# A change to a kernel

A Trainium2 kernel in raw Bass. Each change is traced through the code before it is run; then its result is given, and at the end why.

## The inputs

From the reference program:

~~~python
kernel_name = 'mk_xattn_ffn_d2_seqx_r8_46f43a'
~~~

The reference program's inputs, by name, type and shape:

~~~text
x: float32 [16, 256, 128]
ctx_1024: float32 [16, 1601, 128]
itok_BxS_0_7: int32 [16, 256]
itok_BxS_0_4092: int32 [16, 256]
L0_xattn_Wqj: float32 [128, 128]
L0_xattn_Wkj: float32 [128, 128]
L0_xattn_Wvj: float32 [128, 128]
L0_xattn_Wqi: float32 [128, 128]
L0_xattn_Wki: float32 [128, 128]
L0_xattn_Wvi: float32 [128, 128]
L0_xattn_Wout: float32 [128, 128]
L0_xattn_gain: float32 []
L0_xattn_council_weights: float32 [2]
L0_ffn_Wg: float32 [8, 128]
L0_ffn_bg: float32 [8]
L0_ffn_bias: float32 [8]
L0_ffn_W1: float32 [8, 512, 128]
L0_ffn_b1: float32 [8, 512]
L0_ffn_W2: float32 [8, 128, 512]
L0_ffn_b2: float32 [8, 128]
L0_ffn_Ws1: float32 [512, 128]
L0_ffn_bs1: float32 [512]
L0_ffn_Ws2: float32 [128, 512]
L0_ffn_bs2: float32 [128]
L1_xattn_Wq: float32 [128, 128]
L1_xattn_bq: float32 [128]
L1_xattn_Wk: float32 [128, 128]
L1_xattn_bk: float32 [128]
L1_xattn_Wv: float32 [128, 128]
L1_xattn_bv: float32 [128]
L1_xattn_Wo: float32 [128, 128]
L1_xattn_bo: float32 [128]
L1_ffn_Wm: float32 [128, 128]
L1_ffn_bm: float32 [128]
L1_ffn_expert_emb: float32 [16, 16]
L1_ffn_W1: float32 [16, 16, 64]
L1_ffn_b1: float32 [16, 64]
L1_ffn_W2: float32 [16, 64, 16]
L1_ffn_b2: float32 [16, 16]
L1_ffn_Wo: float32 [128, 128]
L1_ffn_bo: float32 [128]
~~~

## The kernel

This version passes the check below. Parts that the changes do not touch are left out, as marked.

~~~python
from contextlib import ExitStack
import numpy as np
import concourse.bass as bass
from concourse import mybir
F32 = mybir.dt.float32
F32R = mybir.dt.float32r
I32 = mybir.dt.int32
ALU = mybir.AluOpType
ACT = mybir.ActivationFunctionType
AX = mybir.AxisListType.X
P = 128
BATCH, SEQ, D = 16, 256, 128
CTX = 1601
TOKENS = BATCH * SEQ
TILES = TOKENS // P
BT = 4
# ... lines 17 to 25 left out
HEADS, DK = 16, 8
HG = 4
GROUPS = HEADS // HG
KT = -(-CTX // P)
CTXP = KT * P
QT = SEQ // P
SCORE_SCALE1 = 1.0 / float(np.sqrt(DK))
KCH = [(i, min(512, CTX - i)) for i in range(0, CTX, 512)]
# ... lines 34 to 36 left out
class Chain:
    def __init__(self, eng, sem):
        self.eng, self.sem, self.base, self.n = eng, sem, 0, 0
    def mark(self, ins):
        ins.then_inc(self.sem, 1)
        self.n += 1
        return ins
    def settle(self):
        self.eng.wait_ge(self.sem, self.base + self.n)
    def step(self, ins):
        self.mark(ins)
        self.settle()
        return ins
    def at(self, base):
        self.base, self.n = base, 0
def wait(eng, sem, value):
    if isinstance(value, int) and value <= 0:
        return
    eng.wait_ge(sem, value)
# ... lines 56 to 63 left out
        x_sb = top.enter_context(nc.sbuf_tensor("x_sb", [P, TILES, D], F32))
        ident = top.enter_context(nc.sbuf_tensor("ident", [P, P], F32))
# ... lines 66 to 76 left out
        def sb(name, shape):
            return ctx.enter_context(nc.sbuf_tensor(f"{tag}_{name}", shape, F32))
# ... lines 79 to 87 left out
    def take(self, nc, x_sb, t):
        nc.vector.bn_stats(self.stats[:, bass.ds(t, 1), :].rearrange("p a s -> p (a s)"),
                           x_sb[:, bass.ds(t, 1), :].rearrange("p a d -> p (a d)")).then_inc(self.taken, 1)
# ... lines 91 to 116 left out
        def sb(name, shape, dt=F32):
            return ctx.enter_context(nc.sbuf_tensor("A_" + name, shape, dt))
        def ps(name, shape):
            return ctx.enter_context(nc.psum_tensor("A_" + name, shape, F32))
        def sem(name):
            return ctx.enter_context(nc.semaphore("A_" + name))
        DOTS = BT * 2 * WIN
        wq = sb("wq", [P, 2, D])
        wk = sb("wk", [P, 2, D])
        wv = sb("wv", [P, 2, D])
# ... lines 127 to 142 left out
        xt = sb("xt", [P, 2, BT, P])
# ... lines 144 to 146 left out
        probs = sb("probs", [P, 2, WIN, TILES])
# ... lines 148 to 323 left out
                def add_to_stream(k, parity):
                    dve.wait_ge(s_o, k + 1)
                    to = x_sb[:, k * BT:(k + 1) * BT, :]
                    V.tensor_tensor(to, to, ps_o[parity][:], ALU.add).then_inc(s_x1, 1)
                    dve.wait_ge(s_x1, k + 1)
                    for t in range(k * BT, (k + 1) * BT):
                        norm_after.take(nc, x_sb, t)
# ... lines 331 to 406 left out
        def sb(name, shape):
            return ctx.enter_context(nc.sbuf_tensor("B_" + name, shape, F32))
        self.io = io
# ... lines 410 to 418 left out
        self.all = 16 * 7
    def start(self, sp):
        io, s_w = self.io, self.s_w
        for to, name in ((self.w_gate[:], "WgT"), (self.b_up[:], "b_up"), (self.b_down[:], "b_down"),
                         (self.w_up[:], "w_up")):
# ... lines 424 to 428 left out
def expert_layer(nc, io, x_sb, ident, norm, norm_after, loads, loads_after):
    with ExitStack() as ctx:
        def sb(name, shape, dt=F32):
            return ctx.enter_context(nc.sbuf_tensor("B_" + name, shape, dt))
        def ps(name, shape):
            return ctx.enter_context(nc.psum_tensor("B_" + name, shape, F32))
        def sem(name):
            return ctx.enter_context(nc.semaphore("B_" + name))
# ... lines 437 to 442 left out
        xt = sb("xt", [P, BT, P])
# ... lines 444 to 479 left out
        with nc.Block() as block:
# ... lines 481 to 579 left out
            def _(pool):
                for e in range(GROUPS0):
                    pool.wait_ge(s_w_hi, e + 1)
                    nc.gpsimd.tensor_tensor(w_up_lo[:, e, :], w_up[:, e, :], w_up_hi[:, e, :].bitcast(F32),
                                            ALU.subtract).then_inc(s_w_lo, 1)
            @block.vector
            def _(dve):
# ... lines 587 to 594 left out
                def normalize(k, parity):
                    wait(dve, s_tr, k - 1)
                    for i in range(BT):
                        norm.apply(nc, x_sb, k * BT + i, xn[:, parity, i, :]).then_inc(s_xn, 1)
                def scores(k):
                    dve.wait_ge(s_logit, k + 1)
                    chain.at(setup + STEPS * k)
                    for i in range(2):
                        src = ps_g[:, 0:BT * EXPERTS0].rearrange("p (i e) -> p i e", i=BT) if i == 0 else score[:]
                        ins = V.tensor_tensor(score[:], src, b_gate[:, i:i + 1, :].to_broadcast([P, BT, EXPERTS0]),
                                              ALU.add)
                        chain.step(ins) if i == 0 else ins.then_inc(s_z, 1)
                def gates(k, parity):
# ... lines 608 to 620 left out
                    V.tensor_tensor(gate[:, parity, :, 0:EXPERTS0], chosen[:, 0], score[:], ALU.mult).then_inc(s_gate, 1)
                    assert chain.n == STEPS - 1, chain.n
                    dve.wait_ge(s_gate, k + 1)
                STEPS = 1 + 5 * 2 + 1 + 1
                def split_inputs(k, parity):
                    dve.wait_ge(s_xt, k + 1)
                    V.tensor_copy(xt_hi[:, parity], xt[:]).then_inc(s_xt_hi, 1)
                    dve.wait_ge(s_xt_hi, k + 1)
                    V.tensor_tensor(xt_lo[:, parity], xt[:], xt_hi[:, parity].bitcast(F32),
                                    ALU.subtract).then_inc(s_parts, 1)
                def sums(k, parity, last, turn):
                    gates(k, parity)
                    for e in range(GROUPS0):
# ... lines 634 to 636 left out
                        if e == EXPERTS0:
                            V.tensor_tensor(acc[:], acc[:], ps_e[e % 2][:], ALU.add).then_inc(s_acc, BT)
                            dve.wait_ge(s_acc, BT * GROUPS0 * (k + 1))
                            to = x_sb[:, bass.ds(k * BT, BT), :]
                            V.tensor_tensor(to, to, acc[:], ALU.add).then_inc(s_x2, 1)
# ... lines 642 to 645 left out
                        for i in range(BT):
# ... lines 647 to 649 left out
                            else:
                                ins = V.scalar_tensor_tensor(acc[:, i, :], ps_e[e % 2][:, i, :], g, acc[:, i, :],
# ... lines 652 to 665 left out
class HeadAttentionLoads:
    def __init__(self, ctx, nc, io):
        def sb(name, shape):
            return ctx.enter_context(nc.sbuf_tensor("C_" + name, shape, F32))
        self.io = io
        self.weights = [sb(name, shape) for name, shape in (
# ... lines 672 to 688 stand in the diff
        for p in range(2):
            sp.dma_start(self.ctx_t[:, p, :], io["ctx_t"][p]).then_inc(self.s_ctx[p], 16)
def head_attention(nc, io, x_sb, ident, norm, norm_after, loads):
    EXP_LIMIT = 60.0
    PAIRS_KT = (KT - 1) // 2
    SPAN = 2 * PAIRS_KT + 1
    STEPS = 2 * SPAN
    UNITS = 2 * STEPS
    SRING = 3
# ... lines 698 to 703 stand in the diff
        def ps(name, shape):
            return ctx.enter_context(nc.psum_tensor("C_" + name, shape, F32))
# ... lines 706 to 721 stand in the diff
        xt = sb("xt", [P, QT, P])
        q_t = sb("q_t", [P, SEQ])
        q_hi = sb("q_hi", [P, SEQ], F32R)
        q_lo = sb("q_lo", [P, SEQ], F32R)
        q_bound = sb("q_bound", [P, SEQ])
# ... lines 727 to 734 stand in the diff
        den_t = sb("den_t", [P, GROUPS, SEQ])
# ... lines 736 to 742 stand in the diff
        s_q_split = sem("s_q_split")
        s_placed = [sem(f"s_placed{i}") for i in range(2)]
        s_xn = sem("s_xn")
        s_job = sem("s_job")
        s_job_done = sem("s_job_done")
        s_score = sem("s_score")
        s_exp = sem("s_exp")
        s_av = sem("s_av")
        s_o_read = sem("s_o_read")
# ... lines 752 to 784 stand in the diff
                return [(2 * pair, 2 * s), (2 * pair, 2 * s + 1)]
            if s == PAIRS_KT:
                return [(2 * pair, KT - 1), (2 * pair + 1, KT - 1)]
# ... lines 788 to 791 left out
        def bank_before(parity, n):
            at = n - 1
            while (bank(parity, at) if at >= 0 else bank(1 - parity, UNITS + at)) != bank(parity, n):
                at -= 1
# ... lines 796 to 812 stand in the diff
                    if not sums and parity == 0:
                        sp.wait_ge(s_blank, 1)
                    for g in range(GROUPS):
                        for product, part in enumerate((k_hi, k_hi, k_lo)):
                            sp.dma_start(keys[product::4, parity, g, 0:CTX].bitcast(F32),
                                         part[32 * g:32 * g + 32, 0:CTX].bitcast(F32)).then_inc(s_placed[parity], 16)
                    sp.wait_ge(s_q_split, p + 1)
                    for g in range(GROUPS):
                        for product, part in enumerate((q_hi, q_lo, q_hi)):
                            sp.dma_start(queries[product::4, parity, g, :].bitcast(F32),
# ... lines 823 to 845 stand in the diff
                def job(p, parity, turn, n, kind, arg):
                    wait(pe, s_job_done, NJ * p + n)
                    if kind == "turn":
                        pe.wait_ge(s_xn, QT * (p + 1))
# ... lines 850 to 897 stand in the diff
                    for i, (g, kt) in enumerate(cells(step)):
                        for j in range(HG):
                            rows = slice(32 * j, 32 * j + 32)
# ... lines 901 to 905 left out
                def weigh(k, parity, step):
                    pe.wait_ge(s_exp, UNITS * k + 2 * step + 2)
                    if step % SPAN == 0:
                        wait(pe, s_o_read, 2 * k + step // SPAN)
                    for i, (g, kt) in enumerate(cells(step)):
                        for j in range(HG):
                            m = T.matmul(ps_o[32 * j:32 * j + 2 * DK, g % 2, :], values[:, parity, kt, g * HG + j, :],
                                         probs[:, slot(parity, 2 * step + j // 2), j % 2, i, :],
                                         start=(kt == (0 if g % 2 == 0 else KT - 1)),
# ... lines 915 to 937 stand in the diff
                        if n >= LAG:
                            weigh(k, parity, n - LAG)
# ... lines 940 to 949 stand in the diff
                for n, (kind, arg) in enumerate(FIRST_JOBS[:BEFORE_SCORES]):
                    if kind == "turn":
                        pe.wait_ge(s_const, 2)
                    job(0, 0, 0, n, kind, arg)
                maxima(0, 0, 0, BEFORE_SCORES)
# ... lines 955 to 961 stand in the diff
                def exps(k, parity, last, turn):
                    for n in range(UNITS):
                        act.wait_ge(s_score, UNITS * k + n + 1)
                        wait(act, s_av, STEPS * k + (n - PRING) // 2 + 1)
# ... lines 966 to 968 left out
            @block.gpsimd
            def _(pool):
                G = nc.gpsimd
# ... lines 972 to 977 stand in the diff
                chain.step(G.memset(values[:, :, 0:KT - 1].rearrange("p a k h v -> p a (k h v)"), 1.0))
                chain.step(G.memset(values[:, :, KT - 1].rearrange("p a h v -> p a (h v)"), 0.0))
# ... lines 980 to 985 stand in the diff
                V = nc.vector
                rows = CTX - (KT - 1) * P
                chain.mark(V.memset(ps_o[:], 0.0))
                chain.mark(V.memset(den_t[:], 1.0))
                chain.mark(V.memset(ones[:], 1.0))
                def job(p, parity, turn, n, kind, arg):
                    first = isinstance(p, int) and p == 0
                    if kind == "turn":
                        for i in range(QT):
                            norm.apply(nc, x_sb, QT * p + i, xn[:, i, :]).then_inc(s_xn, 1)
                    dve.wait_ge(s_job, NJ * p + n + 1)
                    done = None
                    if kind == "turn":
                        done = V.tensor_copy(xt[:].rearrange("p i t -> p (i t)"), ps_p[:, 0:SEQ])
                    elif kind == "query":
                        chain.step(V.tensor_scalar(q_t[:], ps_p[:, 0:SEQ], bqk[:, 0:1], None, ALU.add))
                        chain.mark(V.tensor_copy(q_hi[:], q_t[:]))
                        chain.step(V.scalar_tensor_tensor(q_bound[:], q_t[:], -1.0, q_t[:], ALU.mult, ALU.max))
# ... lines 1004 to 1031 stand in the diff
                            bv[0:r, :].rearrange("p (h d) -> p h d", h=HEADS).unsqueeze(1).to_broadcast([r, n_kt, HEADS, DK]),
                            ALU.add)
                    elif kind == "bound":
                        chain.step(V.tensor_reduce(over[0:HEADS, 0:1], ps_p[0:HEADS, 0:SEQ], AX, ALU.max))
                        done = V.tensor_scalar(over[0:HEADS, 1:2], over[0:HEADS, 0:1], EXP_LIMIT / SCORE_SCALE1, None, ALU.is_gt)
                    else:
# ... lines 1038 to 1091 stand in the diff
                        if n in TAKE_AT:
                            if TAKE_AT[n] == 0:
# ... lines 1094 to 1128 stand in the diff
            return ctx.enter_context(nc.sbuf_tensor("D_" + name, shape, dt))
        def ps(name, shape):
            return ctx.enter_context(nc.psum_tensor("D_" + name, shape, F32))
        def sem(name):
            return ctx.enter_context(nc.semaphore("D_" + name))
        HG1 = H1 // 2
        EG = 2
# ... lines 1136 to 1144 left out
        part = sb("part", [P, 1])
# ... lines 1146 to 1149 left out
        bo = sb("bo", [P, D])
# ... lines 1151 to 1154 left out
        xt = sb("xt", [P, BLOCK])
# ... lines 1156 to 1172 left out
        ps_p = ps("ps_p", [P, BLOCK])
# ... lines 1174 to 1181 left out
        s_job_done = sem("s_job_done")
# ... lines 1183 to 1190 left out
        s_place = sem("s_place")
# ... lines 1192 to 1212 left out
        def jobs(last):
            at = {**GATES, **({} if last else PREPARE)}
            return {u: (n, at[u]) for n, u in enumerate(sorted(at))}
        def jobs_before(k):
            return NPREP + (NPREP + NGATE) * k
        with nc.Block() as block:
# ... lines 1219 to 1377 left out
            def _(dve):
# ... lines 1379 to 1452 left out
                def gating(k, parity, v):
                    dve.wait_ge(s_down, QUADS * k + v + 1)
                    if v % EG == 0:
                        wait(dve, s_wo, HP * k + v // EG - 1)
                        to = gated[:, v // EG % 2]
                    else:
                        wait(dve, s_gated, HP * k + v // EG)
                        to = gated1[:]
                    V.scalar_tensor_tensor(to, ps_e[:], b_down[:, v % EG:v % EG + 1], gate[:, v % 2],
                                           ALU.add, ALU.mult).then_inc(s_read, 1)
                def add_to_stream(k):
                    dve.wait_ge(s_wo, HP * (k + 1))
                    to = x_sb[:, bass.ds(BT * k, BT), :]
                    V.tensor_tensor(to, to, ps_o[:], ALU.add).then_inc(s_dve_x, 1)
                def experts(k, parity, last, turn):
                    first = isinstance(k, int) and k == 0
                    at = jobs(last)
# ... lines 1470 to 1497 left out
                for n, u in enumerate(sorted(PREPARE)):
# ... lines 1499 to 1507 left out
                    if n == 2:
# ... lines 1509 to 1513 left out
                        V.scalar_tensor_tensor(both, both.bitcast(F32), part[:], flat, ALU.mult,
                                               ALU.add).then_inc(s_const, 1)
# ... lines 1516 to 1523 left out
    io = {n: nc.dram_tensor(n + "_dram", a.shape, mybir.dt.from_np(a.dtype), kind="ExternalInput").ap()
          for n, a in arrays.items()}
# ... lines 1526 to 1529 left out
def lay_out(inputs):
# ... lines 1531 to 1544 left out
    def get(name):
        return np.asarray(inputs[name])
# ... lines 1547 to 1557 left out
        a["L1_xattn_" + n] = c(get("L1_xattn_" + n))
    a["L1_xattn_bqk"] = c(np.stack([get("L1_xattn_bq"), get("L1_xattn_bk")], axis=1))
    a["L1_xattn_bv"], a["L1_xattn_bo"] = c(get("L1_xattn_bv")), c(get("L1_xattn_bo"))
# ... lines 1561 to 1575 stand in the diff
    a["L1_ffn_Wm"], a["L1_ffn_bm"] = c(get("L1_ffn_Wm")), c(get("L1_ffn_bm")[:, None])
    emb, emb_bd = get("L1_ffn_expert_emb"), blank((H1, HD1, H1, E1), f)
    w1, w_up = get("L1_ffn_W1").reshape(PAIRS, 2, HD1, I1), blank((2, 4, HD1, 2, PAIRS, 2, I1), f)
# ... lines 1579 to 1588 left out
        for product in range(4):
# ... lines 1590 to 1603 left out
~~~

## The check

Each version is built for the chip and then run in the instruction-level simulator with its race detector on. The run must end, and the outputs must be finite and agree with the reference within bounds. A version can fail by a data race, a semaphore race, a deadlock, NaN or inf, wrong values, a read of memory that it has not written, or a refusal by the build. The simulator fills memory that was never written with NaN and refuses most reads of bytes that still belong to an earlier tile.

## Change 1, to the kernel above

~~~diff
--- before.py
+++ after.py
@@ -672,17 +672,15 @@
             ("wq", [P, D]), ("wk", [P, D]), ("wv", [P, D]), ("wo", [P, GROUPS, D]), ("bqk", [P, 2]), ("bv", [P, D]),
             ("bo", [P, D]))]
         self.head_sum = sb("head_sum", [P, HEADS])
-        self.place_m = sb("place_m", [HEADS, GROUPS, P])
         self.ctx_t = sb("ctx_t", [P, 2, CTX])
         self.s_w = ctx.enter_context(nc.semaphore("C_s_w"))
-        self.all = 16 * 9
+        self.all = 16 * 8
         self.s_ctx = [ctx.enter_context(nc.semaphore(f"C_s_ctx{i}")) for i in range(2)]
     def start(self, sp):
         io, s_w = self.io, self.s_w
         wq, wk, wv, wo, bqk, bv, bo = self.weights
         for to, name in ((wq, "L1_xattn_Wq"), (wk, "L1_xattn_Wk"), (wv, "L1_xattn_Wv"), (wo, "L1_xattn_Wo_strips"),
-                         (bqk, "L1_xattn_bqk"), (self.head_sum, "head_sum"),
-                         (self.place_m, "place_m")):
+                         (bqk, "L1_xattn_bqk"), (self.head_sum, "head_sum")):
             sp.dma_start(to[:], io[name]).then_inc(s_w, 16)
         for to, name in ((bv, "bv"), (bo, "bo")):
             sp.dma_start(to[:], io["L1_xattn_" + name].partition_broadcast(P)).then_inc(s_w, 16)
@@ -698,6 +696,9 @@
     PRING = 8
     LAG = 2
     PLACE_DMAS = 2 * 3 * GROUPS + 1
+    KEY_AT = [(i, min(256, CTX - i)) for i in range(0, CTX, 256)]
+    TOP_CHUNKS = 4
+    TOP_STEP = (CTX - 512) // (TOP_CHUNKS - 1)
     with ExitStack() as ctx:
         def sb(name, shape, dt=F32):
             return ctx.enter_context(nc.sbuf_tensor("C_" + name, shape, dt))
@@ -706,16 +707,16 @@
         def sem(name):
             return ctx.enter_context(nc.semaphore("C_" + name))
         wq, wk, wv, wo, bqk, bv, bo = loads.weights
-        head_sum, place_m, ctx_t = loads.head_sum, loads.place_m, loads.ctx_t
+        head_sum, ctx_t = loads.head_sum, loads.ctx_t
         s_w, W_ALL, s_ctx = loads.s_w, loads.all, loads.s_ctx
         ones = sb("ones", [P, 1])
         blank = sb("blank", [32, GROUPS * SEQ], F32R)
-        place_m_r = sb("place_m_r", [HEADS, GROUPS, P], F32R)
-        place_r = sb("place_r", [P, 2, GROUPS, P], F32R)
+        stage = sb("stage", [P, HG, P], F32R)
         k_t = sb("k_t", [P, CTX])
         k_hi = sb("k_hi", [P, CTX], F32R)
         k_lo = sb("k_lo", [P, CTX], F32R)
         ends = sb("ends", [P, 4])
+        ends_part = sb("ends_part", [P, 2, len(KEY_AT)])
         keys = sb("keys", [P, 2, GROUPS, CTXP], F32R)
         values = sb("values", [P, 2, KT, HEADS, 2 * DK])
         xn = sb("xn", [P, QT, D])
@@ -727,8 +728,9 @@
         queries = sb("queries", [P, 2, GROUPS, SEQ], F32R)
         over = sb("over", [P, 2])
         flag = sb("flag", [1, 2], I32)
-        top_part = sb("top_part", [P, QT, HEADS, len(KCH)])
-        top_m = sb("top_m", [P, QT, HEADS])
+        top_part = sb("top_part", [P, GROUPS * QT * TOP_CHUNKS, HG])
+        top_m = sb("top_m", [P, GROUPS, QT, HG])
+        top_q = sb("top_q", [P, QT, HEADS])
         minus_m = sb("minus_m", [HEADS, SEQ], F32R)
         probs = sb("probs", [P, PRING, 2, 2, SEQ])
         o_t = sb("o_t", [P, 2, GROUPS, SEQ])
@@ -736,7 +738,9 @@
         ps_s = [ps(f"ps_s{i}", [P, 2, 2, SEQ]) for i in range(SRING)]
         ps_o = ps("ps_o", [P, 2, SEQ])
         ps_p = ps("ps_p", [P, 512])
-        s_place = sem("s_place")
+        s_zero = sem("s_zero")
+        s_minus = sem("s_minus")
+        s_lowered = [sem(f"s_lowered{i}") for i in range(2)]
         s_const = sem("s_const")
         s_blank = sem("s_blank")
         s_split = sem("s_split")
@@ -752,33 +756,33 @@
         s_den = sem("s_den")
         s_fin = sem("s_fin")
         s_fin_read = sem("s_fin_read")
+        s_fin_added = sem("s_fin_added")
+        s_inverted = sem("s_inverted")
+        s_divided = sem("s_divided")
         s_top = sem("s_top")
         s_top_read = sem("s_top_read")
         s_dve = sem("s_dve")
         s_pool = sem("s_pool")
-        s_dve_fin = sem("s_dve_fin")
+        s_stage = sem("s_stage")
         s_seen_pe = sem("s_seen_pe")
         s_seen_dve = sem("s_seen_dve")
-        JOBS = ([("key", i) for i in range(len(KCH))] + [("turn", 0), ("query", 0)]
-                + [("value", i) for i in range(0, KT, 4)] + [("bound", 0), ("count", 0)])
+        VALUES = range(0, KT, 2)
+        JOBS = ([("key", i) for i in range(len(KEY_AT))] + [("turn", 0), ("query", 0), ("bound", 0), ("count", 0)]
+                + [("value", i) for i in VALUES])
         FIRST_JOBS = sorted(JOBS, key=lambda job: (job[0] == "value"))
         BEFORE_SCORES = [kind for kind, _ in FIRST_JOBS].index("value")
         NJ = len(JOBS)
-        JOB_AT = dict(zip((3, 4, 5, 6, 11, 12, 13, 14, 15, 16, 19, 22), range(NJ)))
+        JOB_AT = {u: n for n, u in enumerate((*range(7), *range(8, 15), *range(19, 23)))}
         assert len(JOB_AT) == NJ
-        FIN_AT = {17: 0, 20: 1, 23: 2}
+        FIN_AT = {15: 0, 16: 1, 17: 2, 18: 3}
+        INVERT_AT = {10: 0, 11: 1, 12: 2, 13: 3}
+        ADD_AT = 19
+        FIN_AFTER = sum(1 for u in JOB_AT if u < min(FIN_AT))
         TAKE_AT = {LAG: 1, SPAN + LAG: 0}
-        MAXIMA_AT = STEPS - 2
-        TOPS = HEADS * QT * len(KCH)
-        TOP_FILLS = TOPS + 1 + GROUPS
-        TOP_READS = TOPS + 2 + GROUPS
-        def top_rounds():
-            n = 0
-            for h in range(HEADS):
-                for qt in range(QT):
-                    for i, (at, width) in enumerate(KCH):
-                        yield n, h, qt, i, at, width
-                        n += 1
+        MAXIMA_AT = 22
+        TOP_TURNS = GROUPS * QT
+        TOPS = TOP_TURNS * TOP_CHUNKS * HG
+        TOP_READS = TOPS + 3
         def cells(step):
             pair, s = divmod(step, SPAN)
             if s < PAIRS_KT:
@@ -796,17 +800,21 @@
             return at
         def slot(parity, n):
             return (n + parity * (UNITS % PRING)) % PRING
+        keys_flat = keys[:].rearrange("p a g c -> p (a g c)")
+        queries_flat = queries[:].rearrange("p a g q -> p (a g q)")
+        def key_at(parity, g, i):
+            return parity * GROUPS * CTXP + g * CTXP + i * TOP_STEP
+        def query_at(parity, turned):
+            return parity * GROUPS * SEQ + turned * P
         with nc.Block() as block:
             @block.sync
             def _(sp):
-                sp.dma_start(probs[:, 0].rearrange("p h k q -> p (h k q)"),
-                             io["place"].rearrange("p a g r -> p (a g r)")).then_inc(s_place, 16)
                 def move_sums(b, parity):
                     sp.wait_ge(s_o_read, 2 * (b + 1))
                     for j in range(HG):
                         sp.dma_start(den_t[32 * j:32 * j + DK, :, :],
                                      o_t[32 * j + DK:32 * j + 2 * DK, parity, :, :]).then_inc(s_den, 16)
-                def place(p, parity, load, sums=True):
+                def place(p, parity, turn, load, sums=True):
                     if sums:
                         move_sums(p - 2, parity)
                     sp.wait_ge(s_split, p + 1)
@@ -823,23 +831,30 @@
                                          part[32 * g:32 * g + 32, :].bitcast(F32)).then_inc(s_placed[parity], 16)
                     sp.dma_start(queries[3::4, parity, :, :].rearrange("p g q -> p (g q)").bitcast(F32),
                                  blank[:].bitcast(F32)).then_inc(s_placed[parity], 16)
+                    sp.wait_ge(s_placed[parity], 16 * PLACE_DMAS * (turn + 1))
+                    sp.wait_ge(s_minus, p + 1)
+                    for g in range(GROUPS):
+                        sp.dma_start(queries[3::32, parity, g, :].bitcast(F32),
+                                     minus_m[HG * g:HG * g + HG, :].bitcast(F32)).then_inc(s_lowered[parity], 16)
                     if load:
                         sp.wait_ge(s_job_done, NJ * (p + 1))
                         sp.dma_start(ctx_t[:, parity, :], io["ctx_t"][bass.ds(p + 2, 1)].rearrange(
                             "b p c -> p (b c)")).then_inc(s_ctx[parity], 16)
-                place(0, 0, True, False)
-                place(1, 1, True, False)
+                place(0, 0, 0, True, False)
+                place(1, 1, 0, True, False)
                 with sp.Fori(1, BATCH // 2 - 1) as i:
-                    place(2 * i, 0, True)
-                    place(2 * i + 1, 1, True)
-                place(BATCH - 2, 0, False)
-                place(BATCH - 1, 1, False)
+                    place(2 * i, 0, i, True)
+                    place(2 * i + 1, 1, i, True)
+                place(BATCH - 2, 0, BATCH // 2 - 1, False)
+                place(BATCH - 1, 1, BATCH // 2 - 1, False)
                 move_sums(BATCH - 2, 0)
                 move_sums(BATCH - 1, 1)
             def loaded(eng, parity, turn):
                 eng.wait_ge(s_ctx[parity], 16 * (turn + 1))
             def placed(eng, parity, turn):
                 eng.wait_ge(s_placed[parity], 16 * PLACE_DMAS * (turn + 1))
+            def lowered(eng, parity, turn):
+                eng.wait_ge(s_lowered[parity], 16 * GROUPS * (turn + 1))
             @block.tensor
             def _(pe):
                 T = nc.tensor
@@ -850,48 +865,50 @@
                         for i in range(QT):
                             m = T.transpose(ps_p[:, i * P:(i + 1) * P], xn[:, i, :], ident[:])
                     elif kind == "query":
-                        m = T.matmul(ps_p[:, 0:SEQ], wq[:], xt[:].rearrange("p i t -> p (i t)"), start=True, stop=True)
+                        for j in range(HG):
+                            cols = slice(32 * j, 32 * j + 32)
+                            m = T.matmul(ps_p[cols, 0:SEQ], wq[:, cols], xt[:].rearrange("p i t -> p (i t)"),
+                                         start=True, stop=True)
                     elif kind == "key":
                         if arg == 0:
                             loaded(pe, parity, turn)
-                        at, width = KCH[arg]
-                        m = T.matmul(ps_p[:, 0:width], wk[:], ctx_t[:, parity, at:at + width], start=True, stop=True)
+                        at, width = KEY_AT[arg]
+                        for j in range(HG):
+                            cols = slice(32 * j, 32 * j + 32)
+                            m = T.matmul(ps_p[cols, 0:width], wk[:, cols], ctx_t[:, parity, at:at + width],
+                                         start=True, stop=True)
                     elif kind == "value":
-                        for kt in range(arg, min(arg + 4, KT)):
+                        for kt in range(arg, min(arg + 2, KT)):
                             rows = min(P, CTX - kt * P)
-                            m = T.matmul(ps_p[0:rows, (kt - arg) * D:(kt - arg + 1) * D],
-                                         ctx_t[:, parity, kt * P:kt * P + rows], wv[:], start=True, stop=True)
+                            for r in range(0, rows, 32):
+                                to = min(r + 32, rows)
+                                m = T.matmul(ps_p[r:to, (kt - arg) * D:(kt - arg + 1) * D],
+                                             ctx_t[:, parity, kt * P + r:kt * P + to], wv[:], start=True, stop=True)
                     elif kind == "bound":
                         m = T.matmul(ps_p[0:HEADS, 0:SEQ], head_sum[:], q_bound[:], start=True, stop=True)
                     else:
                         m = T.matmul(ps_p[0:1, 0:1], over[:, 1:2], ones[:], start=True, stop=True)
                     m.then_inc(s_job, 1)
+                pe.sem_inc(s_top, 1)
                 def maxima(p, parity, turn, prepared=NJ):
                     pe.wait_ge(s_job_done, NJ * p + prepared)
                     pe.sem_inc(s_seen_pe, 1)
                     wide = pe.value_load(flag[0:1, parity:parity + 1], min_val=0, max_val=HEADS)
                     with pe.If(wide > 0):
-                        placed(pe, parity, turn)
-                        for n, h, qt, i, at, width in top_rounds():
-                            wait(pe, s_top_read, TOP_READS * p + n)
-                            g, j = divmod(h, HG)
-                            rows = slice(32 * j, 32 * j + 32)
-                            T.matmul(ps_p[:, 0:width + width % 2],
-                                     queries[rows, parity, g, qt * P:(qt + 1) * P],
-                                     keys[rows, parity, g, at:at + width + width % 2],
-                                     start=True, stop=True).then_inc(s_top, 1)
-                        pe.wait_ge(s_top_read, TOP_READS * p + TOPS + 1)
+                        with pe.Fori(0, TOP_TURNS) as turned:
+                            pe.wait_ge(s_stage, HG * (TOP_TURNS * p + turned + 1))
+                            with pe.Fori(0, TOP_CHUNKS) as i:
+                                for j in range(HG):
+                                    pe.wait_ge(s_top_read, TOP_READS * p + HG * (TOP_CHUNKS * turned + i) + j + 1)
+                                    T.matmul(ps_p[:, 0:512], stage[:, j, :],
+                                             keys_flat[:, bass.ds(key_at(parity, turned // QT, i), 512)],
+                                             start=True, stop=True).then_inc(s_top, 1)
+                        pe.wait_ge(s_top_read, TOP_READS * p + TOPS + 3)
                         for qt in range(QT):
-                            m = T.transpose(ps_p[0:HEADS, qt * P:(qt + 1) * P], top_m[:, qt, :], ident[:])
+                            m = T.transpose(ps_p[0:HEADS, qt * P:(qt + 1) * P], top_q[:, qt, :], ident[:])
                         m.then_inc(s_top, 1)
-                        for g in range(GROUPS):
-                            pe.wait_ge(s_top_read, TOP_READS * p + TOPS + 2 + g)
-                            T.matmul(ps_p[:, 0:SEQ], place_r[:, 0, g, :], q_hi[:], start=True, stop=False)
-                            T.matmul(ps_p[:, 0:SEQ], place_r[:, 1, g, :], q_lo[:], start=False, stop=False)
-                            T.matmul(ps_p[:, 0:SEQ], place_m_r[:, g, :], minus_m[:], start=False,
-                                     stop=True).then_inc(s_top, 1)
                     with pe.Else():
-                        pe.sem_inc(s_top, TOP_FILLS)
+                        pe.sem_inc(s_top, TOPS + 1)
                 def scores(k, parity, step):
                     before = max(bank_before(parity, 2 * step + i) for i in range(2))
                     wait(pe, s_exp, UNITS * k + before + 1)
@@ -915,23 +932,30 @@
                                          stop=(kt == (KT - 1 if g % 2 == 0 else KT - 2)))
                     m.then_inc(s_av, 1)
                     return m
-                def finish(b, parity, jobs_before):
-                    pe.wait_ge(s_fin_read, 3 * b + 2)
-                    pe.wait_ge(s_job_done, jobs_before)
-                    for qt in range(QT):
-                        for g in range(GROUPS):
-                            m = T.matmul(ps_p[:, qt * D:(qt + 1) * D], o_t[:, parity, g, qt * P:(qt + 1) * P],
+                def finish(b, parity, jobs_before, piece):
+                    if piece < 2:
+                        pe.wait_ge(s_divided, 2 * b + piece + 1)
+                    if piece == 0:
+                        pe.wait_ge(s_job_done, jobs_before)
+                    qt, half = divmod(piece, 2)
+                    for g in (2 * half, 2 * half + 1):
+                        for j in range(HG):
+                            cols = slice(32 * j, 32 * j + 32)
+                            m = T.matmul(ps_p[cols, qt * D:(qt + 1) * D],
+                                         o_t[:, parity, g, qt * P + 32 * j:qt * P + 32 * j + 32],
                                          wo[:, g, :], start=(g == 0), stop=(g == GROUPS - 1))
-                    m.then_inc(s_fin, 1)
+                    if piece == 3:
+                        m.then_inc(s_fin, 1)
                 def attend(k, parity, last, turn):
                     first = isinstance(k, int) and k == 0
                     for n in range(STEPS):
                         if n == 0:
                             pe.wait_ge(s_job_done, BEFORE_SCORES if first else NJ * (k + 1))
-                            pe.wait_ge(s_top_read, TOP_READS * (k + 1))
+                            pe.wait_ge(s_top_read, TOP_READS * (k + 1) + 1)
                             placed(pe, parity, turn)
+                            lowered(pe, parity, turn)
                         scores(k, parity, n)
-                        if first and n == LAG - 1:
+                        if first and n == 0:
                             for v in range(BEFORE_SCORES, NJ):
                                 job(0, 0, 0, v, *FIRST_JOBS[v])
                             pe.wait_ge(s_job_done, NJ)
@@ -940,10 +964,11 @@
                         elif not first:
                             weigh(k - 1, 1 - parity, STEPS - LAG + n)
                         if n in JOB_AT and not last:
+                            if n == ADD_AT and not first:
+                                pe.wait_ge(s_fin_read, k)
                             job(k + 1, 1 - parity, turn + parity, JOB_AT[n], *JOBS[JOB_AT[n]])
-                        if FIN_AT.get(n) == 2 and not first:
-                            finish(k - 1, 1 - parity, NJ * (k + (1 if last else 2)))
-                            pe.wait_ge(s_fin_read, 3 * k)
+                        if n in FIN_AT and not first:
+                            finish(k - 1, 1 - parity, NJ * (k + 1) + (0 if last else FIN_AFTER), FIN_AT[n])
                         if n == MAXIMA_AT and not last:
                             maxima(k + 1, 1 - parity, turn + parity)
                 pe.wait_ge(s_w, W_ALL)
@@ -955,7 +980,8 @@
                 rounds(pe, BATCH, attend)
                 for n in range(STEPS - LAG, STEPS):
                     weigh(BATCH - 1, 1, n)
-                finish(BATCH - 1, 1, NJ * BATCH)
+                for piece in range(4):
+                    finish(BATCH - 1, 1, NJ * BATCH, piece)
             @block.scalar
             def _(act):
                 norm.root(nc, act)
@@ -972,6 +998,7 @@
                 chain = Chain(pool, s_pool)
                 chain.step(G.memset(blank[:].bitcast(F32), 0.0))
                 chain.step(G.memset(queries[:].bitcast(F32), 0.0))
+                chain.step(G.memset(stage[:].bitcast(F32), 0.0))
                 chain.step(G.memset(keys[:, :, :, CTX:].bitcast(F32), 0.0))
                 chain.step(G.memset(keys[:, :, :, 0:CTX].bitcast(F32), 1.0))
                 pool.sem_inc(s_blank, 1)
@@ -980,6 +1007,15 @@
                 for parity in range(2):
                     chain.step(G.memset(values[0:CTX - (KT - 1) * P, parity, KT - 1, :, DK:], 1.0))
                 pool.sem_inc(s_const, 1)
+                def multiply(b, parity):
+                    for pair in range(2):
+                        half = slice(2 * pair, 2 * pair + 2)
+                        pool.wait_ge(s_inverted, GROUPS * b + 2 * pair + 2)
+                        G.tensor_tensor(o_t[:, parity, half, :], o_t[:, parity, half, :], den_t[:, half, :],
+                                        ALU.mult).then_inc(s_divided, 1)
+                with pool.Fori(0, BATCH // 2) as i:
+                    multiply(2 * i, 0)
+                    multiply(2 * i + 1, 1)
             @block.vector
             def _(dve):
                 chain = Chain(dve, s_dve)
@@ -1004,28 +1040,15 @@
                         V.tensor_tensor(q_lo[:], q_t[:], q_hi[:].bitcast(F32), ALU.subtract).then_inc(s_q_split, 1)
                         done = V.tensor_scalar(q_bound[:], q_bound[:], ends[:, 3:4], None, ALU.mult)
                     elif kind == "key":
-                        at, width = KCH[arg]
-                        evac = V.tensor_scalar(k_t[:, at:at + width], ps_p[:, 0:width], bqk[:, 1:2], None, ALU.add)
-                        done = evac
-                        if arg == len(KCH) - 1:
-                            done = None
-                            evac.then_inc(s_job_done, 1)
-                            dve.wait_ge(s_job_done, NJ * p + n + 1)
-                            k = k_t[:, 0:CTX]
-                            chain.mark(V.tensor_reduce(ends[:, 0:1], k, AX, ALU.max))
-                            chain.step(V.tensor_reduce(ends[:, 1:2], k, AX, ALU.min))
-                            chain.mark(V.tensor_tensor(ends[:, 2:3], ends[:, 0:1], ends[:, 1:2], ALU.add))
-                            chain.step(V.tensor_tensor(ends[:, 3:4], ends[:, 0:1], ends[:, 1:2], ALU.subtract))
-                            chain.step(V.tensor_scalar(ends[:, 2:4], ends[:, 2:4], 0.5, None, ALU.mult))
-                            chain.step(V.tensor_scalar(k, k, ends[:, 2:3], None, ALU.subtract))
-                            if not first:
-                                placed(dve, 1 - parity, turn - 1 + parity)
-                            chain.step(V.tensor_copy(k_hi[:, 0:CTX], k))
-                            V.tensor_tensor(k_lo[:, 0:CTX], k, k_hi[:, 0:CTX].bitcast(F32),
-                                            ALU.subtract).then_inc(s_split, 1)
+                        at, width = KEY_AT[arg]
+                        k = k_t[:, at:at + width]
+                        V.tensor_scalar(k, ps_p[:, 0:width], bqk[:, 1:2], None, ALU.add).then_inc(s_job_done, 1)
+                        dve.wait_ge(s_job_done, NJ * p + n + 1)
+                        chain.mark(V.tensor_reduce(ends_part[:, 0, arg:arg + 1], k, AX, ALU.max))
+                        chain.mark(V.tensor_reduce(ends_part[:, 1, arg:arg + 1], k, AX, ALU.min))
                     elif kind == "value":
-                        n_kt = min(arg + 4, KT) - arg
-                        r = P if n_kt == 4 else rows
+                        n_kt = min(arg + 2, KT) - arg
+                        r = P if n_kt == 2 else rows
                         done = V.tensor_tensor(
                             values[0:r, parity, arg:arg + n_kt, :, 0:DK],
                             ps_p[0:r, 0:n_kt * D].rearrange("p (k h d) -> p k h d", k=n_kt, h=HEADS),
@@ -1038,54 +1061,82 @@
                         done = V.tensor_copy(flag[0:1, parity:parity + 1], ps_p[0:1, 0:1])
                     if done is not None:
                         done.then_inc(s_job_done, 1)
-                JOB_STEPS = 3 + 7 + 1
+                def split_keys(parity, turn, first):
+                    chain.settle()
+                    chain.mark(V.tensor_reduce(ends[:, 0:1], ends_part[:, 0, :], AX, ALU.max))
+                    chain.step(V.tensor_reduce(ends[:, 1:2], ends_part[:, 1, :], AX, ALU.min))
+                    chain.mark(V.tensor_tensor(ends[:, 2:3], ends[:, 0:1], ends[:, 1:2], ALU.add))
+                    chain.step(V.tensor_tensor(ends[:, 3:4], ends[:, 0:1], ends[:, 1:2], ALU.subtract))
+                    chain.step(V.tensor_scalar(ends[:, 2:4], ends[:, 2:4], 0.5, None, ALU.mult))
+                    if not first:
+                        placed(dve, 1 - parity, turn - 1 + parity)
+                    chain.step(V.tensor_scalar(k_hi[:], k_t[:], ends[:, 2:3], None, ALU.subtract))
+                    V.scalar_tensor_tensor(k_lo[:], k_t[:], ends[:, 2:3], k_hi[:].bitcast(F32),
+                                           ALU.subtract, ALU.subtract).then_inc(s_split, 1)
+                JOB_STEPS = 3 + 2 * len(KEY_AT) + 6 + 1
                 def prepare(p, parity, turn, n):
                     if n == 0:
                         chain.at(setup + JOB_STEPS * p)
                     job(p, parity, turn, n, *JOBS[n])
+                    if n == len(KEY_AT) - 1:
+                        split_keys(parity, turn, False)
                     if n == NJ - 1:
                         assert chain.n == JOB_STEPS, chain.n
-                def maxima(p, parity, prepared=NJ):
+                dve.sem_inc(s_top_read, 1)
+                def maxima(p, parity, turn, prepared=NJ):
+                    if not (isinstance(p, int) and p == 0):
+                        lowered(dve, 1 - parity, turn - 1 + parity)
+                    V.memset(minus_m[:].bitcast(F32), 0.0).then_inc(s_zero, 1)
+                    dve.wait_ge(s_zero, p + 1)
                     dve.wait_ge(s_job_done, NJ * p + prepared)
                     dve.sem_inc(s_seen_dve, 1)
                     wide = dve.value_load(flag[0:1, parity:parity + 1], min_val=0, max_val=HEADS)
                     with dve.If(wide > 0):
-                        for n, h, qt, i, at, width in top_rounds():
-                            dve.wait_ge(s_top, TOP_FILLS * p + n + 1)
-                            V.tensor_reduce(top_part[:, qt, h, i:i + 1], ps_p[:, 0:width], AX,
-                                            ALU.max).then_inc(s_top_read, 1)
-                        dve.wait_ge(s_top_read, TOP_READS * p + TOPS)
-                        V.tensor_reduce(top_m[:], top_part[:], AX, ALU.max, negate=True).then_inc(s_top_read, 1)
-                        dve.wait_ge(s_top, TOP_FILLS * p + TOPS + 1)
+                        placed(dve, parity, turn)
+                        with dve.Fori(0, TOP_TURNS) as turned:
+                            dve.wait_ge(s_top, (TOPS + 1) * p + HG * TOP_CHUNKS * turned + 1)
+                            for j in range(HG):
+                                rows = slice(32 * j, 32 * j + 32)
+                                V.tensor_copy(stage[rows, j, :], queries_flat[rows, bass.ds(query_at(parity, turned), P)].bitcast(
+                                    F32)).then_inc(s_stage, 1)
+                            with dve.Fori(0, TOP_CHUNKS) as i:
+                                for j in range(HG):
+                                    dve.wait_ge(s_top, (TOPS + 1) * p + HG * (TOP_CHUNKS * turned + i) + j + 2)
+                                    V.tensor_reduce(top_part[:, bass.ds(TOP_CHUNKS * turned + i, 1), j],
+                                                    ps_p[:, 0:512], AX, ALU.max).then_inc(s_top_read, 1)
+                        dve.wait_ge(s_top_read, TOP_READS * p + TOPS + 1)
+                        V.tensor_reduce(top_m[:].rearrange("p g q j -> p (g q) j"),
+                                        top_part[:].rearrange("p (t i) j -> p t j i", i=TOP_CHUNKS), AX, ALU.max,
+                                        negate=True).then_inc(s_top_read, 1)
+                        dve.wait_ge(s_top_read, TOP_READS * p + TOPS + 2)
+                        V.tensor_copy(top_q[:].rearrange("p q (g j) -> p q g j", g=GROUPS),
+                                      top_m[:].rearrange("p g q j -> p q g j")).then_inc(s_top_read, 1)
+                        dve.wait_ge(s_top, (TOPS + 1) * (p + 1) + 1)
                         V.tensor_copy(minus_m[:], ps_p[0:HEADS, 0:SEQ]).then_inc(s_top_read, 1)
-                        for g in range(GROUPS):
-                            dve.wait_ge(s_top, TOP_FILLS * p + TOPS + 2 + g)
-                            V.tensor_copy(queries[:, parity, g, :], ps_p[:, 0:SEQ]).then_inc(s_top_read, 1)
+                        dve.wait_ge(s_top_read, TOP_READS * (p + 1) + 1)
                     with dve.Else():
+                        dve.sem_inc(s_stage, HG * TOP_TURNS)
                         dve.sem_inc(s_top_read, TOP_READS)
+                    dve.sem_inc(s_minus, 1)
                 def take_o(b, parity, pair):
                     dve.wait_ge(s_av, STEPS * b + SPAN * (pair + 1))
                     if pair == 0:
                         wait(dve, s_fin, b - 1)
                     V.tensor_copy(o_t[:, parity, 2 * pair:2 * pair + 2, :], ps_o[:]).then_inc(s_o_read, 1)
-                def finish(b, parity, step):
-                    if step < 2:
-                        dve.wait_ge(s_den, 16 * HG * (b + 1))
-                        half = slice(2 * step, 2 * step + 2)
-                        den = den_t[:, half, :].rearrange("p g q -> p (g q)")
-                        fin.step(V.reciprocal(den, den))
-                        V.tensor_tensor(o_t[:, parity, half, :], o_t[:, parity, half, :], den_t[:, half, :],
-                                        ALU.mult).then_inc(s_fin_read, 1)
-                    else:
-                        dve.wait_ge(s_fin, b + 1)
-                        to = x_sb[:, bass.ds(QT * b, QT), :]
-                        fin.step(V.tensor_tensor(to, to, ps_p[:].rearrange("p (i d) -> p i d", i=BT)[:, 0:QT, :], ALU.add))
-                        V.tensor_tensor(to, to, bo[:].unsqueeze(1).to_broadcast([P, QT, D]),
-                                        ALU.add).then_inc(s_fin_read, 1)
-                        dve.wait_ge(s_fin_read, 3 * b + 3)
-                        for i in range(QT):
-                            norm_after.take(nc, x_sb, QT * b + i)
-                fin = Chain(dve, s_dve_fin)
+                def invert(b, g):
+                    dve.wait_ge(s_den, 16 * HG * (b + 1))
+                    V.reciprocal(den_t[:, g, :], den_t[:, g, :]).then_inc(s_inverted, 1)
+                def add_to_stream(b):
+                    dve.wait_ge(s_fin, b + 1)
+                    to = x_sb[:, bass.ds(QT * b, QT), :]
+                    V.tensor_tensor(to, to, ps_p[:].rearrange("p (i d) -> p i d", i=BT)[:, 0:QT, :],
+                                    ALU.add).then_inc(s_fin_read, 1)
+                    dve.wait_ge(s_fin_read, b + 1)
+                    V.tensor_tensor(to, to, bo[:].unsqueeze(1).to_broadcast([P, QT, D]),
+                                    ALU.add).then_inc(s_fin_added, 1)
+                    dve.wait_ge(s_fin_added, b + 1)
+                    for i in range(QT):
+                        norm_after.take(nc, x_sb, QT * b + i)
                 def attend(k, parity, last, turn):
                     first = isinstance(k, int) and k == 0
                     for n in range(STEPS):
@@ -1094,35 +1145,32 @@
                                 take_o(k, parity, 0)
                             elif not first:
                                 take_o(k - 1, 1 - parity, 1)
+                        if n == ADD_AT and not first:
+                            add_to_stream(k - 1)
                         if n in JOB_AT and not last:
                             prepare(k + 1, 1 - parity, turn + parity, JOB_AT[n])
-                        if n in FIN_AT and not first:
-                            fin.at(3 * (k - 1) + FIN_AT[n])
-                            finish(k - 1, 1 - parity, FIN_AT[n])
+                        if n in INVERT_AT and not first:
+                            invert(k - 1, INVERT_AT[n])
                         if n == MAXIMA_AT and not last:
-                            maxima(k + 1, 1 - parity)
+                            maxima(k + 1, 1 - parity, turn + parity)
                 dve.wait_ge(s_w, W_ALL)
-                for n in range(len(KCH)):
+                for n in range(len(KEY_AT)):
                     job(0, 0, 0, n, *FIRST_JOBS[n])
+                split_keys(0, 0, True)
                 norm.statistics(nc, dve, chain)
-                dve.wait_ge(s_place, 16)
-                chain.mark(V.tensor_copy(place_m_r[:], place_m[:]))
-                chain.step(V.tensor_copy(place_r[:].rearrange("p a g r -> p (a g r)"),
-                                         probs[:, 0].rearrange("p h k q -> p (h k q)")))
                 V.memset(over[:], 0.0).then_inc(s_const, 1)
                 dve.wait_ge(s_const, 2)
-                for n in range(len(KCH), BEFORE_SCORES):
+                for n in range(len(KEY_AT), BEFORE_SCORES):
                     job(0, 0, 0, n, *FIRST_JOBS[n])
                 setup = chain.n - JOB_STEPS
-                maxima(0, 0, BEFORE_SCORES)
+                maxima(0, 0, 0, BEFORE_SCORES)
                 for n in range(BEFORE_SCORES, NJ):
                     job(0, 0, 0, n, *FIRST_JOBS[n])
                 rounds(dve, BATCH, attend)
                 take_o(BATCH - 1, 1, 1)
-                for step in range(3):
-                    fin.at(3 * (BATCH - 1) + step)
-                    finish(BATCH - 1, 1, step)
-                dve.wait_ge(s_fin_read, 3 * BATCH)
+                for g in range(GROUPS):
+                    invert(BATCH - 1, g)
+                add_to_stream(BATCH - 1)
 def head_experts(nc, io, x_sb, ident, norm):
     with ExitStack() as ctx:
         def sb(name, shape, dt=F32):
@@ -1561,15 +1609,6 @@
     strips = np.zeros((HG, 32, GROUPS, D), np.float32)
     strips[:, 0:DK] = get("L1_xattn_Wo").reshape(GROUPS, HG, DK, D).transpose(1, 2, 0, 3)
     a["L1_xattn_Wo_strips"] = strips.reshape(P, GROUPS, D)
-    place = np.zeros((P, 2, GROUPS, P), np.float32)
-    place_m = np.zeros((HEADS, GROUPS, P), np.float32)
-    for h in range(HEADS):
-        g, j = divmod(h, HG)
-        place_m[h, g, 32 * j + 3] = 1
-        for d in range(DK):
-            for product, part in enumerate((0, 1, 0)):
-                place[h * DK + d, part, g, 32 * j + 4 * d + product] = 1
-    a["place"], a["place_m"] = place, place_m
     a["head_sum"] = np.repeat(np.eye(HEADS, dtype=np.float32), DK, axis=0)
     blank = np.zeros
     f = np.float32
~~~

### Trace

1. The hunks, in order.
- Loads: `place_m` goes, and `all` becomes 16*8.
- Constants: `KEY_AT`, `TOP_CHUNKS`, `TOP_STEP`. Buffers: `stage`, `ends_part`, `top_q` come and `place_r`, `place_m_r` go; `top_part` and `top_m` are reshaped.
- Semaphores: `s_zero`, `s_minus`, `s_lowered`, `s_fin_added`, `s_inverted`, `s_divided`, `s_stage` come; `s_place`, `s_dve_fin` go.
- Schedule tables: `JOB_AT`, `FIN_AT`, `INVERT_AT`, `ADD_AT`, `MAXIMA_AT`.
- SP: the place load goes, and `place` gains a placed wait, an `s_minus` wait and four DMAs.
- PE: jobs are cut into 32-column tiles, `maxima` becomes loops over `stage`, and `finish` comes in four pieces.
- Pool: memset of `stage`, plus `multiply`.
- DVE: `split_keys`, new `maxima`, `invert`, `add_to_stream`. Host: the place arrays go.

2. Loads. Six names plus bv and bo make eight DMAs, so 128 is right. No printed line still names `place_m` or `io["place"]`. Space falls: `stage` adds 2 KiB, while `place_m`, `place_m_r` and `place_r` free 8 KiB.

3. Tables. `KEY_AT` has 7 entries, the last (1536, 65). VALUES has 7, so NJ = 7+4+7 = 18. `JOB_AT` has 7+7+4 = 18 keys, and the assertion holds. SPAN is 13 and STEPS 26. `FIN_AFTER` counts keys below 15, which is 14. BEFORE_SCORES is 11.

4. Chain counts. Seven key jobs mark 14. `split_keys` makes mark, step, mark, step, step, step = 6. The query makes 3 and bound 1. The total is 24, equal to `JOB_STEPS`. For p=1 the base is setup+24, the count reached after the first jobs.

5. Can `split_keys` read unfinished data? `chain.settle()` covers every `ends_part` reduction, and each reduction followed a wait on `s_job_done`. `k_lo` computes (k − mid) − k_hi after `chain.step` on `k_hi`. Does the next key job overwrite `k_t` while `k_lo` reads it? Its `s_job` wait needs a PE job issued after `placed(pe, ...)`, which needs SP past `s_split`. That ordering is enough.

6. SP. PLACE_DMAS is 25: 12 keys, 12 queries, one blank. With turn=0 the new wait is 400, the full sum, so the blank write to rows 3::4 lands before the minus_m rows. `queries[3::32]` selects rows 3, 35, 67, 99 and receives heads 4g..4g+3. Key rows 3::4 hold 1.0 from the pool memset, so each score gains −m for its own head. Group counting is 64 per turn, as in `lowered`.

7. Could SP and DVE hold each other? place(1) waits on `s_minus` 2, from DVE in attend(0) at step 22. DVE reaches it through `lowered(dve, 0, 0)`, which place(0) produces after `s_minus` 1. At k=7, `invert(6, 0)` needs move_sums(6) inside place(8). SP finished place(7) on maxima(7) and jobs 7, both of attend(6), and `s_o_read` 14 comes at step 2. For k=15, move_sums(14) follows place(15), whose `s_minus` 16 came in attend(14). No cycle appears.

8. `minus_m`. The memset follows the `lowered` wait for p−1, so the DMA has read the old bytes. `s_zero` is awaited before the copy or the `s_minus` increment. In the narrow branch zeros are sent, as intended.

9. Wide branch counts. `TOPS` is 8*4*4 = 128. Both semaphores start at 1.
- p=0, first trip: PE waits `s_stage` 4 and `s_top_read` 1; the matmul makes `s_top` 2, and DVE waits 2.
- Trip n=1 needs `s_top_read` 2, after the reduction.
- turned=4: DVE waits `s_top` 65, meaning 64 matmuls are done with the old stage.
- Last: the reductions reach 129, `top_m` 130 and `top_q` 131; PE waits TOPS+3 = 131. The transposes make `s_top` 130 = 129*1+1, and `minus_m` makes 132 = 131+1.
The Else branches add 129, 131 and 32, the same totals.

10. Wide branch data. `TOP_STEP` is 363: chunks start at 0, 363, 726, 1089, and the last ends at 1601. The spans overlap and cover all keys with no padding. The largest offset end is 6656+4992+1601 = 13249, under 13312. Query offset is turned*128, matching g*256+qt*128. `stage[:, j, :]` is non-zero only on rows 32j..32j+31, because pool zeroed it before `s_blank` and DVE copies only those rows, after `placed`. Row 3 is still blank then, since lowering needs `s_minus`. `top_part` index turned*4+i fits the `(t i)` view, and `top_q` reorders to heads g*4+j.

11. Tiled jobs. `ps_p[cols, ...]` starts at 0, 32, 64, 96, matching the weight columns. For kt=12 rows are 65, cut 0–32, 32–64, 64–65, and DVE reads 65 rows of one tile. `start=True` clears only its quadrant, per the Trainium skill's PSUM page, and each job group is complete by itself. Different column tiles may write one bank together, on the same page.

12. `finish`. Piece 0 opens columns 0–127 in each quadrant with g=0 and piece 1 closes with g=3; pieces 2 and 3 do the other half. Does another job clear `ps_p` between pieces? `JOB_AT` has no step 15–18. Step 19 waits `s_fin_read` k before its job. The last attend has no such wait; is finish(15) free to overwrite what add 14 reads? It waits `s_divided` 31, which needs invert(15), issued after DVE awaited `s_fin_read` 15. That is ordered.

13. `multiply` on pool uses SBUF operands only, so the bar on PSUM operands does not touch it. Pair 0 of b needs `s_inverted` 4b+2 and pair 1 needs 4b+4; increments are four per b. `o_t` den rows have been copied because invert waits `s_den`. Next suspicion: move_sums(b+1) overwrites `den_t` while pool still reads. It waits `s_o_read` 2(b+2), thus take_o(b+1, 1), thus weigh steps that PE issues after finish(b), which waited `s_divided` 2b+2. Other `den_t` rows hold 1.0, whose reciprocal stays 1.0.

14. Waits at steps 10–15. DVE inverts at 10–13 without needing PE's finish, and pool follows. At n=15 PE runs weigh(13), needing `s_o_read` 2k+1 from take_o(k, 0), which needs `s_av` of weigh 12, issued at n=14. `take_o(k, 0)` also waits `s_fin` k−1, protecting `o_t` of k−2. Progress holds.

15. `add_to_stream` waits `s_fin_read` b+1 before the second add and `s_fin_added` b+1 before the statistics. The flag buffer is rewritten only after later PE jobs.

16. Weighing. No fault was met. The riskiest new access is the DMA into `den_t` against the pool multiply, closed by `pe.wait_ge(s_divided, 2 * b + piece + 1)` ahead of the weigh steps behind `s_o_read`. A remaining doubt is whether the builder takes `turned // QT` and the loops nested in an If; the printed lines do not settle it. The forecast is a pass.

Verdict before the run: it passes the check (chance of passing: 87 in 100).

### Result

The version passed the check.

## Why change 1 passed

A near version deadlocked:

~~~text
DeadlockException: Deadlock detected!
simulate(): machine quiescent with 7 timeline(s) still parked — deadlock:
  Core 0: DVE waits for PE, PE waits for DVE.
  The program has branches, so an instruction said to be still to come may never run.
  Core 0: DVE is stuck at I-9444 (TensorTensor, kernel.py:1052): C_s_job (Sem177) is 50 and must be >= 51. PE I-5581 (Matmult, kernel.py:878) adds 1 on each pass of its loop, and PE is stuck in that loop at I-6150; 35 more instructions would add to it.
[cut]
~~~

From that version to this one:

~~~diff
--- before.py
+++ after.py
@@ -1146,10 +1146,10 @@
                             elif not first:
                                 take_o(k - 1, 1 - parity, 1)
+                        if n == ADD_AT and not first:
+                            add_to_stream(k - 1)
                         if n in JOB_AT and not last:
                             prepare(k + 1, 1 - parity, turn + parity, JOB_AT[n])
                         if n in INVERT_AT and not first:
                             invert(k - 1, INVERT_AT[n])
-                        if n == ADD_AT and not first:
-                            add_to_stream(k - 1)
                         if n == MAXIMA_AT and not last:
                             maxima(k + 1, 1 - parity, turn + parity)
~~~

The easiest place to break is step 19 of `attend`, where PE and DVE meet in both directions. PE runs `pe.wait_ge(s_fin_read, k)` before the next job's matmuls, because those overwrite `ps_p`, which still holds the finished projection. `s_fin_read` rises only in DVE's `add_to_stream(k - 1)`. DVE's `prepare` for the same step waits for that PE job. So `if n == ADD_AT and not first: add_to_stream(k - 1)` must stand before `prepare` on DVE, as it does here.

The near version had `prepare` first. At k=1 the job belongs to p=2, and `JOB_AT[19]` is 14, a value job. DVE waits `s_job` for 18*2+14+1 = 51, the number in the message, and its stuck TensorTensor is the value job's evacuation. PE likely stands at `s_fin_read` 1 (the message does not name that wait) and has issued only 50 jobs. The add that would release it lies behind DVE's stuck instruction.

The deciding rule comes from the code: each engine runs its stream in order, and two opposite waits close a cycle when, on each engine, the instruction that would release the other lies behind its own wait. The message confirms that DVE and PE wait for each other. A hang of the near version on a chip is not run.

The trace in hindsight. The forecast was right, but the deciding place was only half traced. Step 12 read PE's side: "Step 19 waits `s_fin_read` k before its job". Step 14 covered steps 10–15 only, and step 15 looked inside `add_to_stream` without placing it against `prepare`. No step tested the DVE order at step 19. Step 16 ranked the `den_t` access highest, a sound closure but of another risk.

The recount agrees: 18 jobs, 24 chain steps, 25 placing DMAs, 128 maxima rounds and last offset 13249.

The pass settles step 16's doubt about the builder taking `turned // QT` and the loops nested in an If. Whether the check's inputs take the wide branch at run time is not shown.

To carry over. When a change makes one engine wait for another's read before refilling a shared PSUM tile inside a step, lay both engines' orders for that step side by side, and check that the releasing read comes before the reader's wait for the refill.
